# A change to a kernel

A Trainium2 kernel in raw Bass. Each change is traced through the code before it is run; then its result is given, and at the end why.

## The inputs

From the reference program:

~~~python
kernel_name = 'mk_conv_attn_hybrid_d2_conv_nchw256_r4_d4c63b'
~~~

The reference program's inputs, by name, type and shape:

~~~text
x: float32 [4, 64, 16, 16]
L0_conv_proj1_w: float32 [64, 64]
L0_conv_proj1_b: float32 [64]
L0_conv_conv0_w: float32 [64, 1, 5, 5]
L0_conv_conv0_b: float32 [64]
L0_conv_inproj_w: float32 [64, 64]
L0_conv_inproj_b: float32 [64]
L0_conv_dw_w: float32 [64, 1, 3, 3]
L0_conv_dw_b: float32 [64]
L0_conv_ln_g: float32 [64]
L0_conv_ln_b: float32 [64]
L0_conv_off_w: float32 [64, 144]
L0_conv_off_b: float32 [144]
L0_conv_mask_w: float32 [64, 72]
L0_conv_mask_b: float32 [72]
L0_conv_outproj_w: float32 [64, 64]
L0_conv_outproj_b: float32 [64]
L0_conv_conv_w: float32 [64, 64]
L0_conv_conv_b: float32 [64]
L0_conv_proj2_w: float32 [64, 64]
L0_conv_proj2_b: float32 [64]
L1_attn_att_w: float32 [192]
L1_attn_z_w: float32 [64, 128]
L1_attn_z_b: float32 [64]
L1_attn_r_w: float32 [64, 128]
L1_attn_r_b: float32 [64]
L1_attn_f_w: float32 [64, 128]
L1_attn_f_b: float32 [64]
L1_ffn_router_w: float32 [8, 64]
L1_ffn_w1: float32 [8, 64, 64]
L1_ffn_b1: float32 [8, 64]
L1_ffn_w2: float32 [8, 64, 64]
L1_ffn_b2: float32 [8, 64]
~~~

## The kernel

This version passes the check below. Parts that the changes do not touch are left out, as marked.

~~~python
from contextlib import ExitStack
import concourse.bass as bass
from concourse import mybir
ALU = mybir.AluOpType
ACT = mybir.ActivationFunctionType
AX_X = mybir.AxisListType.X
F32 = mybir.dt.float32
BF16 = mybir.dt.bfloat16
I32 = mybir.dt.int32
P = 128
B, C, H, W = 4, 64, 16, 16
BL = 2
BH = B // BL
HW = H * W
N = BL * HW
IT = HW // P
G, GC, K3 = 8, 8, 3
NPT = K3 * K3
XL = 4
XQ = W // XL
XG = XL * G
VW = XL * C
OM = 3 * G * NPT
E = 8
EP = E // 2
K5 = 5
UP, HP = W + 4, W + 2
VP = W + 4
VWX = XL + 4
PE5, DVE5 = 10, 10
PE3, DVE3 = 3, 3
AR = 3
MERGED = 4
WARM = 8, 4, 5, 6
QB = 4
PARTS = 3
FIELDS = [
    ("proj1", P), ("w5", 25), ("w3", 9), ("b_proj1", 1), ("b_conv0", 1), ("b_dw", 1), ("g_ln", 1), ("b_ln", 1),
    ("eps", 1), ("one", 1), ("minus_one", 1), ("b_proj2", 1), ("b_outproj", 1), ("b_conv", 1), ("wb", 1), ("wc", 1),
    ("b_z", 1), ("b_r", 1), ("b_f", 1), ("b1", EP), ("ident", P), ("wa", BH),
    ("ident2", C), ("center", P), ("mean", P),
    ("inproj", C), ("b_inproj", C), ("offmask", OM), ("b_offmask", OM),
    ("outproj_t", P), ("conv", P), ("proj2", P), ("proj2_t", P),
    ("zx", P), ("za", P), ("rx", P), ("ra", P), ("fx", P), ("fa", P),
    ("w1", EP * BH * P), ("w2", EP * C), ("router", BH * E), ("b2", C), ("pick", EP * P), ("rank", E),
    ("base", 2 * NPT * XL), ("grid", W),
]
COL = {}
# ... lines 49 to 52 left out
NCOL = _at
CUTS = [0, COL["ident2"][0], COL["inproj"][0], COL["outproj_t"][0], COL["w1"][0], NCOL]
def conv_attn_moe(nc, A_x, A_w, v_dram, out):
    ctx = ExitStack()
    with ctx:
        def sb(name, shape, dt=F32):
            return ctx.enter_context(nc.sbuf_tensor(name, shape, dt))
        def sem(name):
            return ctx.enter_context(nc.semaphore(name))
        wts = sb("wts", [P, NCOL])
        def w(name, a=0, b=None, p0=0, p1=P):
            at, width = COL[name]
            return wts[p0:p1, at + a:at + (width if b is None else b)]
        def half(bh):
            return bh * 64, bh * 64 + 64
# ... lines 68 to 106 left out
        prod = sb("prod", [P, BL, K5, K5, VW])
# ... lines 108 to 126 left out
        taken = {"prod": 0, "terms": 0}
        def late(*shape, place="prod"):
            size = 1
            for n in shape:
                size *= n
            whole = (prod[:, :, :, :, :].rearrange("p b y x c -> p b (y x c)") if place == "prod"
                     else terms[:, :, :, :, :].rearrange("p b x y c -> p b (x y c)"))
            assert taken[place] + size <= whole.shape[2]
            flat = whole[:, :, taken[place]:taken[place] + size]
            taken[place] += size
            return flat if len(shape) == 1 else flat.rearrange("p b (a n) -> p b a n", a=shape[0])
# ... lines 138 to 145 left out
        prT = late(BH, IT * HW)
# ... lines 147 to 154 left out
        sq2 = late(HW)
        lnv2 = late(HW)
        rstd2 = late(HW)
        sq3 = late(HW)
        lnv3 = late(HW, place="terms")
        rstd3 = late(HW, place="terms")
# ... lines 161 to 171 left out
        NT = IT * BH
# ... lines 173 to 194 left out
        ps = ctx.enter_context(nc.psum_tensor("ps", [P, BL * QB, 512], F32))
        def bank(bl, i):
            return ps[:, bl * QB + i, :]
# ... lines 198 to 238 left out
        ym_done = sem("ym_done")
        terms_done = sem("terms_done")
        over_done = sem("over_done")
        over_total = sem("over_total")
        far_set = sem("far_set")
        a5_done = sem("a5_done")
        prod_done = sem("prod_done")
        sum_done = sem("sum_done")
        samp_done = sem("samp_done")
        slow_done = sem("slow_done")
        side_terms_done = sem("side_terms_done")
        merge_done = sem("merge_done")
        last_merged = sem("last_merged")
        sT_done = sem("sT_done")
        sT_copied = sem("sT_copied")
        attn0_done = sem("attn0_done")
        zu_done = sem("zu_done")
        t0_done = sem("t0_done")
        t0_copied = sem("t0_copied")
        t0h_done = sem("t0h_done")
        sq2_done = sem("sq2_done")
        var2_done = sem("var2_done")
        ln2_done = sem("ln2_done")
        rstd2_done = sem("rstd2_done")
        xh_done = sem("xh_done")
        q_done = sem("q_done")
        xtok_done = sem("xtok_done")
        xtok_copied = sem("xtok_copied")
        acol_copied = sem("acol_copied")
        scores_done = sem("scores_done")
        smax_done = sem("smax_done")
        amax_done = sem("amax_done")
        nbias_done = sem("nbias_done")
        exp_done = sem("exp_done")
        prinv_done = sem("prinv_done")
        norm_done = sem("norm_done")
        pT_done = sem("pT_done")
        pT_copied = sem("pT_copied")
        att_done = sem("att_done")
        att_copied = sem("att_copied")
        gates_done = sem("gates_done")
        r_done = sem("r_done")
        z_done = sem("z_done")
        f_done = sem("f_done")
        rx_done = sem("rx_done")
        fz_done = sem("fz_done")
        gsum_done = sem("gsum_done")
        t2_done = sem("t2_done")
        d3_done = sem("d3_done")
        sq3_done = sem("sq3_done")
        var3_done = sem("var3_done")
        ln3_done = sem("ln3_done")
        rstd3_done = sem("rstd3_done")
        x2_done = sem("x2_done")
        base_done = sem("base_done")
# ... lines 294 to 315 left out
        def grid(ap):
            return ap.rearrange("p (y x) -> p y x", y=H)
        def tokens(tile, bl, bh, xl):
            p0, p1_ = half(bh)
            return tile[p0:p1_, bl, xl:HW:XL]
        def om_ps(bl):
            return ps[:, bl * QB + 2:bl * QB + 4, :].rearrange("p b (k c) -> p (b k) c", k=2)
        def off_ps(bl):
            return om_ps(bl)[:, :, 0:2 * NPT * G].rearrange("p x (q g) -> p q x g", g=G)
        def msk_ps(bl):
            return om_ps(bl)[:, :, 2 * NPT * G:OM].rearrange("p x (q g) -> p q x g", g=G)
        def points(ap):
            return ap.rearrange("p (q x g) -> p q x g", x=XL, g=G)
        def a5_rows(bl, first, last):
            i, at = (0, first) if first < AR else (1, first - AR)
            return bank(bl, i)[:, at * K5 * XG:(at + last - first) * K5 * XG].rearrange(
                "p (y x c) -> p y x c", x=K5, c=XG)
        block = ctx.enter_context(nc.Block())
        @block.sync
        def _(sp):
# ... lines 336 to 342 left out
            for bl in range(BL):
# ... lines 344 to 349 left out
                for dy in range(K5):
                    for bh in range(BH):
                        p0, p1_ = half(bh)
                        rows = bass.AP(v_dram.tensor, v_dram[BL * bh + bl, dy].offset,
                                       [[VP * C, H], [VW, XQ], [1, VWX * C]])
                        sp.dma_start(v_win[p0:p1_, bl, dy, :], rows).then_inc(v_windowed[bl], 16)
            for bl in range(BL):
                sp.wait_ge(res_done, bl + 1)
# ... lines 358 to 360 left out
        def _(pool):
# ... lines 362 to 372 left out
            def add_scaled(scaled, count, part, step, ready):
                for k in range(1, count):
                    for bl in range(BL):
                        pool.wait_ge(ready, BL * k + bl + 1)
                        if k > 1:
                            pool.wait_ge(step[bl], k - 1)
                        g.tensor_tensor(part[:, bl, :], scaled[:, bl, 0, :] if k == 1 else part[:, bl, :],
                                        scaled[:, bl, k, :], ALU.add).then_inc(step[bl], 1)
            add_scaled(scaled5, N5, part5, part5_step, scaled5_done)
            add_scaled(scaled3, N3, part3, part3_step, scaled3_done)
# ... lines 383 to 389 left out
                if i < PARTS - 1:
                    pool.wait_ge(b2_step, 2 * i + 1)
                    g.tensor_tensor(b2_rest[:, i, :], left, b2_parts[:, i, :], ALU.subtract).then_inc(b2_step, 1)
                    pool.wait_ge(b2_step, 2 * i + 2)
                    left = b2_rest[:, i, :]
            def side_terms(bl):
                pool.wait_ge(ym_done, bl + 1)
                pool.wait_ge(hats_done, 2 * bl + 2)
                g.tensor_tensor(terms[:, bl, K3 - 1, :, :], ym[:, bl, :, :],
                                hat[:, bl, K3 - 1, 0, :].unsqueeze(1).broadcast_to([P, K3, NPT * XG]),
                                ALU.mult).then_inc(side_terms_done, 1)
            def merge(bl):
                for dy in range(MERGED):
                    pool.wait_ge(prod_done, K5 * bl + dy + 1)
                    into = prod[:, bl, dy, 0:2, :]
                    g.tensor_tensor(into, into, prod[:, bl, dy, 3:5, :], ALU.add).then_inc(merge_done, 1)
                    if dy == 1:
                        pool.wait_ge(merge_done, (MERGED + 1) * bl + 2)
                        top = prod[:, bl, 0, 0:2, :]
                        g.tensor_tensor(top, top, into, ALU.add).then_inc(merge_done, 1)
            for bl in range(BL):
                side_terms(bl)
            for bl in range(BL):
                merge(bl)
                pool.wait_ge(far_set, bl + 1)
                is_far = pool.value_load(far[0:1, bl:bl + 1], min_val=0, max_val=1)
                with pool.If(is_far > 0):
                    pool.wait_ge(samp_done, bl + 1)
                    pos = s_pos[:, bl, :, :].rearrange("p c n -> p (c n)")
                    g.tensor_tensor(pos, hat[:, bl, 2, :, :].rearrange("p c n -> p (c n)"),
                                    hat[:, bl, 0, :, :].rearrange("p c n -> p (c n)"), ALU.subtract)
                    g.memset(s_out[:, :], 0.0)
                    pool.drain()
                    base = w("base").rearrange("p (q x) -> p q x", x=XL).unsqueeze(3).broadcast_to([P, 2 * NPT, XL, G])
                    g.tensor_tensor(points(pos), points(pos), base, ALU.add)
                    pool.drain()
                    g0 = COL["grid"][0]
                    def hats(dst, axis, coordinate):
                        at = wts[:, bass.ds(g0 + coordinate, 1)].broadcast_to([P, NPT * XG])
                        g.tensor_tensor(dst, s_pos[:, bl, axis, :], at, ALU.subtract)
                        pool.drain()
                        g.tensor_scalar(s_min[:, :], dst, 0.0, None, ALU.min)
                        pool.drain()
                        g.tensor_scalar(dst, dst, 0.0, None, ALU.max)
                        pool.drain()
                        g.tensor_tensor(dst, s_min[:, :], dst, ALU.subtract)
                        pool.drain()
                        g.tensor_scalar(dst, dst, 1.0, 0.0, ALU.add, ALU.max)
                        pool.drain()
# ... lines 439 to 470 left out
            for bl in range(BL):
                pool.wait_ge(x2_done, bl + 1)
                pool.wait_ge(t2_done, bl + 1)
                g.tensor_tensor(base_out[:, bl, :], t2[:, bl, :], x2[:, bl, :], ALU.add).then_inc(base_done, 1)
        @block.scalar
        def _(act):
            a = nc.scalar
            LN_EXP = "natural_log_exp_and_others"
# ... lines 479 to 489 left out
            def scale_taps(first, count, side, padded, weights, scaled, done):
                for k in range(count):
                    y0, x0 = (first + k) // side, (first + k) % side
                    for bl in range(BL):
                        a.activation(grid(scaled[:, bl, k, :]), padded[:, bl, y0:y0 + H, x0:x0 + W], ACT.Copy,
                                     scale=w(weights, first + k, first + k + 1)).then_inc(done, 1)
# ... lines 496 to 499 left out
            a.activation(b_oc[:, :], bank(0, 3)[:, P:P + 1], ACT.Identity, bias=w("b_conv"))
            a.activation(w2c[:, :], bank(0, 3)[:, 2 * P:3 * P], ACT.Copy).then_inc(combos_copied, 1)
            for bl in range(BL):
                act.wait_ge(h_ready, bl + 1)
                a.activation(grid(h_dense[:, bl, :]), hpad[:, bl, 1:1 + H, 1:1 + W], ACT.Copy).then_inc(h_copied, 1)
            scale_taps(PE3 + DVE3, N3, 3, hpad, "w3", scaled3, scaled3_done)
            a.activation(xb[:, :, :], x_in[:, :, :], ACT.Identity, bias=w("b_proj2")).then_inc(xb_ready, 1)
            def square(bl, src, dst, ready, done):
                act.wait_ge(ready, bl + 1)
                a.activation(dst[:, bl, :], src, ACT.Square).then_inc(done, 1)
            def inverse_std(bl, log, dst, ready, between, done):
                act.wait_ge(ready, bl + 1)
                at = HW if between is ln1_done else 0
                a.activation(log[:, bl, :], bank(bl, 1)[:, at:at + HW], ACT.Ln, bias=w("eps")).then_inc(between, 1)
                act.wait_ge(between, bl + 1)
                a.activation(dst[:, bl, :], log[:, bl, :], ACT.Exp, scale=-0.5).then_inc(done, 1)
            for bl in range(BL):
                act.wait_ge(v_done, bl + 1)
                a.activation(v_tok[:, bl, :], bank(bl, 0)[:, 0:VW], ACT.Copy).then_inc(v_copied, 1)
            for bl in range(BL):
                square(bl, bank(bl, 1)[:, 0:HW], sq, d1_done, sq1_done)
# ... lines 521 to 528 left out
            def hats(bl):
                act.wait_ge(off_done, bl + 1)
                a.activation(lg[:, bl, :, :].rearrange("p q (x g) -> p q x g", g=G), msk_ps(bl),
                             ACT.Copy).then_inc(lg_copied, 1)
                a.activation(points(o_abs[:, bl, :]), off_ps(bl), ACT.Abs).then_inc(abs_done, 1)
                hat_x = [points(hat[:, bl, k, :, :].rearrange("p c n -> p (c n)")) for k in range(K3)]
# ... lines 535 to 543 left out
            def over(bl):
                act.wait_ge(abs_done, bl + 1)
                a.activation(s_pos[:, bl, :, :].rearrange("p c n -> p (c n)"), o_abs[:, bl, :], ACT.Relu,
                             bias=w("minus_one"), accum_out=over_sum[:, bl:bl + 1]).then_inc(over_done, 1)
            def samples(bl):
                act.wait_ge(sT_done, bl + 1)
                a.activation(samp_t[:, bl, :].rearrange("p (q x) -> p x q", x=XL),
                             bank(bl, 0)[:, 0:HW].rearrange("p (x q) -> p x q", x=XL), ACT.Copy).then_inc(sT_copied, 1)
            def copy_tokens(bl):
                act.wait_ge(xtok_done, bl + 1)
                both_it = bank(bl, 2).rearrange("p (t c) -> p t c", t=IT)
                a.activation(a_col[:, bl, :, :], both_it[:, :, P:P + BH], ACT.Copy).then_inc(acol_copied, 1)
                a.activation(xh_tok[:, bl, :, :], both_it[:, :, 0:P], ACT.Copy).then_inc(xtok_copied, 1)
            def softmax_exp(bl):
                act.wait_ge(nbias_done, bl + 1)
                for bh in range(BH):
                    for it in range(IT):
                        a.activation(pr[:, bl, bh * IT + it, :], bank(bl, bh)[:, it * HW:(it + 1) * HW], ACT.Exp,
                                     bias=nbias[:, bl, it, bh:bh + 1],
                                     accum_out=prsum[:, bl, it, bh:bh + 1]).then_inc(exp_done, 1)
            def copy_turned(bl):
                act.wait_ge(pT_done, 2 * bl + 1)
                a.activation(prT[:, bl, 0, :], bank(bl, 3), ACT.Copy).then_inc(pT_copied, 1)
            def copy_att(bl):
                act.wait_ge(att_done, bl + 1)
                a.activation(att[:, bl, :], bank(bl, 0)[:, 0:HW], ACT.Copy).then_inc(att_copied, 1)
            def gates(bl):
                act.wait_ge(gates_done, 3 * bl + 1)
                a.activation(rt[:, bl, :], bank(bl, 1)[:, 0:HW], ACT.Tanh, bias=half_rf[:, 0:1],
                             scale=0.5).then_inc(r_done, 1)
                act.wait_ge(gates_done, 3 * bl + 2)
                a.activation(zt[:, bl, :], bank(bl, 2)[:, 0:HW], ACT.Tanh, bias=w("b_z")).then_inc(z_done, 1)
                act.wait_ge(gates_done, 3 * bl + 3)
                a.activation(ft[:, bl, :], bank(bl, 3)[:, 0:HW], ACT.Tanh, bias=half_rf[:, 1:2],
                             scale=0.5).then_inc(f_done, 1)
            hats(0)
            hats(1)
            over(0)
            over(1)
            samples(0)
            square(0, bank(0, 3)[:, 0:HW], sq2, t0_done, sq2_done)
            samples(1)
            inverse_std(0, lnv2, rstd2, var2_done, ln2_done, rstd2_done)
            copy_tokens(0)
            square(1, bank(1, 3)[:, 0:HW], sq2, t0_done, sq2_done)
            softmax_exp(0)
            inverse_std(1, lnv2, rstd2, var2_done, ln2_done, rstd2_done)
            a.preload_act_table_set("exp_and_others")
            copy_turned(0)
            copy_tokens(1)
            softmax_exp(1)
            copy_att(0)
            act.wait_ge(half_set, 2)
            gates(0)
            copy_turned(1)
            square(0, bank(0, 0)[:, 0:HW], sq3, d3_done, sq3_done)
            copy_att(1)
            gates(1)
            a.preload_act_table_set(LN_EXP)
            inverse_std(0, lnv3, rstd3, var3_done, ln3_done, rstd3_done)
            square(1, bank(1, 0)[:, 0:HW], sq3, d3_done, sq3_done)
            inverse_std(1, lnv3, rstd3, var3_done, ln3_done, rstd3_done)
            for bl in range(BL):
                act.wait_ge(rsub_done, bl + 1)
                a.activation(rexp[:, bl, :, :], rsub[:, bl, :, :], ACT.Exp).then_inc(rexp_done, 1)
            a.preload_act_table(ACT.Gelu)
            for ep in range(EP):
                for bl in range(BL):
                    act.wait_ge(hid_done, ep * BL + bl + 1)
                    a.activation(h_act[:, bl, ep, :].rearrange("p (b n) -> p b n", b=BH),
                                 ps[:, bl * QB:bl * QB + BH, 0:HW], ACT.Gelu,
                                 bias=w("b1", ep, ep + 1)).then_inc(gelu_done, 1)
        @block.vector
        def _(dve):
# ... lines 618 to 622 left out
            def taps(first, count, side, acc, padded, weights, bias, step, ready):
                for k in range(first, first + count):
                    for bl in range(BL):
                        src = padded[:, bl, k // side:k // side + H, k % side:k % side + W]
                        to = grid(acc[:, bl, :])
                        if k == first:
                            dve.wait_ge(ready, bl + 1)
                            v.tensor_scalar(to, src, w(weights, k, k + 1), w(bias), ALU.mult,
                                            ALU.add).then_inc(step[bl], 1)
                        else:
                            dve.wait_ge(step[bl], k - first)
                            v.scalar_tensor_tensor(out=to, in0=src, scalar=w(weights, k, k + 1), in1=to,
                                                   op0=ALU.mult, op1=ALU.add).then_inc(step[bl], 1)
            taps(PE5, DVE5, 5, acc5, upad, "w5", "b_conv0", acc5_step, u_ready)
            dve.wait_ge(pads_zero, 2)
            for bl in range(BL):
                dve.wait_ge(conv5_done, bl + 1)
                dve.wait_ge(acc5_step[bl], DVE5)
                v.tensor_tensor(hpad[:, bl, 1:1 + H, 1:1 + W], grid(bank(bl, 1)[:, 0:HW]), grid(acc5[:, bl, :]),
                                ALU.add).then_inc(h_ready, 1)
            taps(PE3, DVE3, 3, acc3, hpad, "w3", "b_dw", acc3_step, h_ready)
            for bl in range(BL):
                dve.wait_ge(rstd1_done, bl + 1)
                v.tensor_tensor(xn[:, bl, :], bank(bl, 1)[:, 0:HW], rstd[:, bl, :], ALU.mult).then_inc(xn_done, 1)
            def softmax(bl):
                dve.wait_ge(lg_copied, bl + 1)
                v.tensor_reduce(lmax[:, bl, :], lg[:, bl, :, :].rearrange("p q x -> p x q"), AX_X,
                                ALU.max).then_inc(lmax_done, 1)
                dve.wait_ge(lmax_done, bl + 1)
                v.tensor_tensor(lsub[:, bl, :, :], lg[:, bl, :, :],
                                lmax[:, bl, :].unsqueeze(1).broadcast_to([P, NPT, XG]),
                                ALU.subtract).then_inc(lsub_done, 1)
                if bl == 0:
                    dve.wait_ge(abs_done, bl + 1)
                    v.tensor_scalar(hat[:, bl, 1, :, :].rearrange("p c n -> p (c n)"), o_abs[:, bl, :], -1.0, 1.0,
                                    ALU.mult, ALU.add).then_inc(near_hat, 1)
            def window_terms(bl):
                dve.wait_ge(near_hat, bl + 1)
                dve.wait_ge(hats_done, 2 * bl + 2)
                dve.wait_ge(prob_done, bl + 1)
                v.tensor_tensor(ym[:, bl, :, :], hat[:, bl, :, 1, :],
                                prob[:, bl, :].unsqueeze(1).broadcast_to([P, K3, NPT * XG]),
                                ALU.mult).then_inc(ym_done, 1)
                dve.wait_ge(ym_done, bl + 1)
                for jx in range(K3 - 1):
                    v.tensor_tensor(terms[:, bl, jx, :, :], ym[:, bl, :, :],
                                    hat[:, bl, jx, 0, :].unsqueeze(1).broadcast_to([P, K3, NPT * XG]),
                                    ALU.mult).then_inc(terms_done, 1)
            def inverse_sum(bl):
                v.tensor_reduce(psum_p[:, bl, :], prob[:, bl, :].rearrange("p (q x) -> p x q", q=NPT), AX_X,
                                ALU.add).then_inc(psum_done, 1)
                dve.wait_ge(psum_done, bl + 1)
                v.reciprocal(rsum[:, bl, :], psum_p[:, bl, :]).then_inc(rsum_done, 1)
            def products(bl, dy):
                if dy == 0:
                    dve.wait_ge(v_windowed[bl], 16 * BH * K5)
                    dve.wait_ge(a5_done, bl + 1)
                row = v_win[:, bl, dy, 0:VW]
                win = bass.AP(row.tensor, row.offset, [list(row.ap[0]), [C, K5], [GC, XG], [1, GC]])
                v.tensor_tensor(prod[:, bl, dy, :, :].rearrange("p d (x c) -> p d x c", c=GC), win,
                                a5_rows(bl, dy, dy + 1)[:, 0].unsqueeze(3).broadcast_to([P, K5, XG, GC]),
                                ALU.mult).then_inc(prod_done, 1)
                if dy == K5 - 1:
                    dve.wait_ge(prod_done, K5 * (bl + 1))
                    into = prod[:, bl, dy, 0:2, :]
                    v.tensor_tensor(into, into, prod[:, bl, dy, 3:5, :], ALU.add).then_inc(last_merged, 1)
            def flags(bl):
                dve.wait_ge(over_total, bl + 1)
                v.tensor_scalar(far[:, bl:bl + 1], bank(bl, 2)[0:1, 0:1], 0.0, None, ALU.is_gt).then_inc(far_set, 1)
            def normalise(bl):
                dve.wait_ge(sum_done, bl + 1)
                dve.wait_ge(rsum_done, bl + 1)
                v.tensor_tensor(samp[:, bl, :].rearrange("p (x c) -> p x c", c=GC),
                                bank(bl, 2)[:, 0:VW].rearrange("p (x c) -> p x c", c=GC),
                                rsum[:, bl, :].unsqueeze(2).broadcast_to([P, XG, GC]), ALU.mult).then_inc(samp_done, 1)
            def gate_u(bl):
                dve.wait_ge(attn0_done, bl + 1)
                dve.wait_ge(u_ready, bl + 1)
                dve.wait_ge(combos_copied, 1)
                v.scalar_tensor_tensor(out=grid(zu[:, bl, :]), in0=grid(bank(bl, 2)[:, 0:HW]), scalar=b_oc[:, 0:1],
                                       in1=upad[:, bl, 2:2 + H, 2:2 + W], op0=ALU.add,
                                       op1=ALU.mult).then_inc(zu_done, 1)
            def copy_t0(bl):
                dve.wait_ge(t0_done, bl + 1)
                dve.wait_ge(xb_ready, 1)
                v.tensor_tensor(t0[:, bl, :], bank(bl, 0)[:, 0:HW], xb[:, bl, :], ALU.add).then_inc(t0_copied, 1)
            def normed2(bl):
                dve.wait_ge(rstd2_done, bl + 1)
                v.tensor_tensor(xh[:, bl, :], bank(bl, 3)[:, 0:HW], rstd2[:, bl, :], ALU.mult).then_inc(xh_done, 1)
                dve.wait_ge(xh_done, bl + 1)
                v.tensor_scalar(q[:, bl, :], xh[:, bl, :], w("wc"), w("wb"), ALU.mult, ALU.add).then_inc(q_done, 1)
            def score_max(bl):
                dve.wait_ge(scores_done, bl + 1)
                for bh in range(BH):
                    v.tensor_reduce(smax[:, bl, :, bh], bank(bl, bh).rearrange("p (t j) -> p t j", t=IT), AX_X,
                                    ALU.max).then_inc(smax_done, 1)
                dve.wait_ge(smax_done, BH * (bl + 1))
                dve.wait_ge(acol_copied, bl + 1)
                v.tensor_tensor(a_max[:, bl, :, :], smax[:, bl, :, :], a_col[:, bl, :, :],
                                ALU.add).then_inc(amax_done, 1)
                dve.wait_ge(amax_done, bl + 1)
                v.tensor_tensor(nbias[:, bl, :, :], a_col[:, bl, :, :], a_max[:, bl, :, :],
                                ALU.subtract).then_inc(nbias_done, 1)
            def t0_xh(bl):
                dve.wait_ge(t0_copied, bl + 1)
                dve.wait_ge(xh_done, bl + 1)
                v.scalar_tensor_tensor(out=t0h[:, bl, :], in0=xh[:, bl, :], scalar=0.5, in1=t0[:, bl, :], op0=ALU.mult,
                                       op1=ALU.add).then_inc(t0h_done, 1)
            def inverse_rows(bl):
                for bh in range(BH):
                    dve.wait_ge(exp_done, BH * IT * bl + IT * (bh + 1))
                    v.reciprocal(prinv[:, bl, :, bh], prsum[:, bl, :, bh]).then_inc(prinv_done, 1)
                    dve.wait_ge(prinv_done, BH * bl + bh + 1)
                    for it in range(IT):
                        v.tensor_scalar(norm[:, bl, bh * IT + it, :], w("ident"), prinv[:, bl, it, bh:bh + 1], None,
                                        ALU.mult).then_inc(norm_done, 1)
            def copy_turned(bl):
                dve.wait_ge(pT_done, 2 * bl + 2)
                v.tensor_copy(prT[:, bl, 1, :], bank(bl, 2)).then_inc(pT_copied, 1)
            def gated(bl):
                dve.wait_ge(r_done, bl + 1)
                v.scalar_tensor_tensor(out=rx_[:, bl, :], in0=rt[:, bl, :], scalar=0.5, in1=xh[:, bl, :], op0=ALU.mult,
                                       op1=ALU.mult).then_inc(rx_done, 1)
                dve.wait_ge(rx_done, bl + 1)
                dve.wait_ge(t0h_done, bl + 1)
                v.tensor_tensor(gsum[:, bl, :], rx_[:, bl, :], t0h[:, bl, :], ALU.add).then_inc(gsum_done, 1)
                dve.wait_ge(z_done, bl + 1)
                dve.wait_ge(f_done, bl + 1)
                v.scalar_tensor_tensor(out=fz_[:, bl, :], in0=ft[:, bl, :], scalar=1.0, in1=zt[:, bl, :], op0=ALU.add,
                                       op1=ALU.mult).then_inc(fz_done, 1)
                dve.wait_ge(fz_done, bl + 1)
                dve.wait_ge(gsum_done, bl + 1)
                v.scalar_tensor_tensor(out=t2[:, bl, :], in0=fz_[:, bl, :], scalar=0.5, in1=gsum[:, bl, :],
                                       op0=ALU.mult, op1=ALU.add).then_inc(t2_done, 1)
            def normed3(bl):
                dve.wait_ge(rstd3_done, bl + 1)
                v.tensor_tensor(x2[:, bl, :], bank(bl, 0)[:, 0:HW], rstd3[:, bl, :], ALU.mult).then_inc(x2_done, 1)
            softmax(0)
            window_terms(0)
            softmax(1)
            window_terms(1)
            products(0, 0)
            flags(0)
            products(0, 1)
            inverse_sum(0)
            products(0, 2)
            products(0, 3)
            flags(1)
            products(0, 4)
            products(1, 0)
            inverse_sum(1)
            products(1, 1)
            products(1, 2)
            normalise(0)
            products(1, 3)
            products(1, 4)
            gate_u(0)
            copy_t0(0)
            normalise(1)
            normed2(0)
            gate_u(1)
            score_max(0)
            copy_t0(1)
            t0_xh(0)
            normed2(1)
            inverse_rows(0)
            score_max(1)
            copy_turned(0)
            t0_xh(1)
            inverse_rows(1)
            gated(0)
            copy_turned(1)
            normed3(0)
            gated(1)
            normed3(1)
            def routed(build, *outside):
                for bl in range(BL):
                    for signal in outside:
                        dve.wait_ge(signal, bl + 1)
                    if steps[0]:
                        dve.wait_ge(route_step[bl], steps[0])
                    build(bl).then_inc(route_step[bl], 1)
                steps[0] += 1
            def over_e(t, bl):
                return t[:, bl, :].unsqueeze(2).broadcast_to([P, NT, E])
            def logits(bl):
                return bank(bl, 2)[:, 0:NT * E].rearrange("p (t e) -> p t e", e=E)
            steps = [0]
            rank = w("rank").unsqueeze(1).broadcast_to([P, NT, E])
            routed(lambda b: v.tensor_reduce(rmax[:, b, :], logits(b), AX_X, ALU.max), route_done)
            for bl in range(BL):
                dve.wait_ge(route_step[bl], 1)
                v.tensor_tensor(rsub[:, bl, :, :], logits(bl), over_e(rmax, bl), ALU.subtract).then_inc(rsub_done, 1)
            routed(lambda b: v.scalar_tensor_tensor(out=r1[:, b, :, :], in0=rsub[:, b, :, :], scalar=0.0, in1=rank,
                                                    op0=ALU.is_equal, op1=ALU.mult), rsub_done)
            routed(lambda b: v.tensor_reduce(k1[:, b, :], r1[:, b, :, :], AX_X, ALU.max))
            routed(lambda b: v.tensor_tensor(p1[:, b, :, :], rank, over_e(k1, b), ALU.is_equal))
            routed(lambda b: v.scalar_tensor_tensor(out=rest[:, b, :, :], in0=p1[:, b, :, :], scalar=-1e30,
# ... lines 821 to 856 left out
            for bl in range(BL):
                dve.wait_ge(y_done, (EP - 1) * BL + bl + 1)
                dve.wait_ge(base_done, bl + 1)
                v.tensor_tensor(res[:, bl, :], bank(bl, 3)[:, 0:HW], base_out[:, bl, :], ALU.add).then_inc(res_done, 1)
        @block.tensor
        def _(pe):
            def mm(out_, lhsT, rhs, start=True, stop=True):
                return nc.tensor.matmul(out_, lhsT, rhs, start=start, stop=stop, skip_group_check=True)
            def keep_warm(n, into):
                for _ in range(n):
                    mm(into, idle[:, 0:P], idle[:, :])
# ... lines 868 to 928 left out
            def window_weights(bl):
                pe.wait_ge(v_copied, bl + 1)
                pe.wait_ge(xn_done, bl + 1)
                for jx in range(K3):
                    if jx < K3 - 1:
                        pe.wait_ge(terms_done, (K3 - 1) * bl + jx + 1)
                    else:
                        pe.wait_ge(side_terms_done, bl + 1)
                    for jy in range(K3):
                        term = terms[:, bl, jx, jy, :].rearrange("p (i j c) -> p j i c", i=K3, j=K3)
                        cut = AR - jy
                        last = mm(a5_rows(bl, jy, AR)[:, :, jx:jx + K3, :], w("ident"), term[:, 0:cut],
                                  jx == 0 and jy == 0, jx == K3 - 1 and jy == K3 - 1)
                        if jy:
                            last = mm(a5_rows(bl, AR, AR + jy)[:, :, jx:jx + K3, :], w("ident"), term[:, cut:K3],
                                      jx == 0 and jy == 1, jx == K3 - 1 and jy == K3 - 1)
                last.then_inc(a5_done, 1)
            def flags(bl):
                pe.wait_ge(over_done, bl + 1)
                pe.wait_ge(hats_done, 2 * bl + 2)
                mm(bank(bl, 2)[0:1, 0:1], over_sum[:, bl:bl + 1], w("one")).then_inc(over_total, 1)
            def window_sum(bl, dy):
                if dy == 0:
                    pe.wait_ge(far_set, bl + 1)
                pe.wait_ge(prod_done, K5 * bl + dy + 1)
                if dy < MERGED:
                    pe.wait_ge(merge_done, (MERGED + 1) * bl + max(dy + 2, 3))
                else:
                    pe.wait_ge(last_merged, bl + 1)
                for dx in range(2 if dy == 1 else 0, 3):
                    last = mm(bank(bl, 2)[:, 0:VW], w("ident"), prod[:, bl, dy, dx, :],
                              dy == 0 and dx == 0, dy == K5 - 1 and dx == 2)
                if dy == K5 - 1:
                    last.then_inc(sum_done, 1)
            def to_channels(bl):
                pe.wait_ge(samp_done, bl + 1)
                pe.wait_ge(slow_done, bl + 1)
                for xl in range(XL):
                    for bh in range(BH):
                        p0, p1_ = half(bh)
                        last = mm(bank(bl, 0)[p0:p1_, xl * 64:xl * 64 + 64], samp[p0:p1_, bl, xl * C:(xl + 1) * C],
                                  w("ident2", p0=p0, p1=p1_))
                last.then_inc(sT_done, 1)
            def shortcut(bl):
                pe.wait_ge(xb_ready, 1)
                mm(bank(bl, 3)[:, 0:HW], w("center"), xb[:, bl, :], True, False)
            def project(bl):
                pe.wait_ge(sT_copied, bl + 1)
                mm(bank(bl, 2)[:, 0:HW], w_oc[:, :], samp_t[:, bl, :]).then_inc(attn0_done, 1)
            def close_l0(bl):
                pe.wait_ge(zu_done, bl + 1)
                mm(bank(bl, 3)[:, 0:HW], w2c[:, :], zu[:, bl, :], False, True)
                mm(bank(bl, 0)[:, 0:HW], w("proj2"), zu[:, bl, :]).then_inc(t0_done, 1)
            def variance(bl, tile, ready, done):
                pe.wait_ge(ready, bl + 1)
                mm(bank(bl, 1)[:, 0:HW], w("mean"), tile[:, bl, :]).then_inc(done, 1)
            def scores(bl, it):
                if it == 0:
                    pe.wait_ge(q_done, bl + 1)
                    pe.wait_ge(t0_copied, bl + 1)
                for m in range(2):
                    for bh in range(BH):
                        p0, p1_ = half(bh)
                        o0, o1 = half(m)
                        c0 = it * P + m * 64
                        last = mm(bank(bl, bh)[o0:o1, it * HW:(it + 1) * HW], q[p0:p1_, bl, c0:c0 + 64],
                                  xh[p0:p1_, bl, :])
                if it == IT - 1:
                    last.then_inc(scores_done, 1)
            def token_major(bl):
                pe.wait_ge(xh_done, bl + 1)
                at = COL["ident"][0]
                for it in range(IT):
                    last = mm(bank(bl, 2)[:, it * HW:it * HW + P + BH], xh[:, bl, it * P:(it + 1) * P],
                              wts[:, at:at + P + BH])
                last.then_inc(xtok_done, 1)
            def turn(bl):
                for bh in range(BH):
                    pe.wait_ge(norm_done, BH * IT * bl + IT * (bh + 1))
                    if bh:
                        pe.wait_ge(xtok_copied, bl + 1)
                    for it in range(IT):
                        for jt in range(IT):
                            c0 = jt * HW + it * P
                            last = mm(bank(bl, 3 - bh)[:, c0:c0 + P], pr[:, bl, bh * IT + it, jt * P:(jt + 1) * P],
                                      norm[:, bl, bh * IT + it, :])
                    last.then_inc(pT_done, 1)
                mm(bank(bl, 1)[:, 0:HW], w("rx"), xh[:, bl, :], True, False)
            def attend(bl):
                pe.wait_ge(pT_copied, 2 * bl + 2)
                for jt in range(IT):
                    for bh in range(BH):
                        p0, p1_ = half(bh)
                        last = mm(bank(bl, 0)[p0:p1_, 0:HW], xh_tok[:, bl, jt, p0:p1_],
                                  prT[:, bl, bh, jt * HW:(jt + 1) * HW], jt == 0, jt == IT - 1)
                last.then_inc(att_done, 1)
                mm(bank(bl, 2)[:, 0:HW], w("zx"), xh[:, bl, :], True, False)
                mm(bank(bl, 3)[:, 0:HW], w("fx"), xh[:, bl, :], True, False)
            def gates(bl):
                pe.wait_ge(att_copied, bl + 1)
                for i, name in enumerate(("ra", "za", "fa")):
                    mm(bank(bl, 1 + i)[:, 0:HW], w(name), att[:, bl, :], False, True).then_inc(gates_done, 1)
            def centre3(bl):
                pe.wait_ge(cenh_set, 1)
                pe.wait_ge(gsum_done, bl + 1)
                mm(bank(bl, 0)[:, 0:HW], w("center"), gsum[:, bl, :], True, False)
                pe.wait_ge(fz_done, bl + 1)
                mm(bank(bl, 0)[:, 0:HW], cenh[:, :], fz_[:, bl, :], False, True).then_inc(d3_done, 1)
            keep_warm(WARM[3], bank(1, 0))
            window_weights(0)
            flags(0)
            window_weights(1)
            shortcut(0)
            for dy in range(K5):
                window_sum(0, dy)
                if dy == 0:
                    flags(1)
                    shortcut(1)
            window_sum(1, 0)
            window_sum(1, 1)
            to_channels(0)
            window_sum(1, 2)
            project(0)
            window_sum(1, 3)
            close_l0(0)
            window_sum(1, 4)
            to_channels(1)
            variance(0, sq2, sq2_done, var2_done)
            project(1)
            scores(0, 0)
            scores(0, 1)
            close_l0(1)
            token_major(0)
            variance(1, sq2, sq2_done, var2_done)
            turn(0)
            scores(1, 0)
            scores(1, 1)
            token_major(1)
            attend(0)
            gates(0)
            turn(1)
            centre3(0)
            attend(1)
            variance(0, sq3, sq3_done, var3_done)
            gates(1)
            centre3(1)
            variance(1, sq3, sq3_done, var3_done)
            def route(bl):
                pe.wait_ge(x2_done, bl + 1)
                for it in range(IT):
                    last = mm(bank(bl, 2)[:, it * BH * E:(it + 1) * BH * E], x2[:, bl, it * P:(it + 1) * P], w("router"))
                last.then_inc(route_done, 1)
            def hidden(ep, bl):
                if ep:
                    pe.wait_ge(gelu_done, (ep - 1) * BL + bl + 1)
                for bh in range(BH):
                    at = (ep * BH + bh) * P
                    last = mm(bank(bl, bh)[:, 0:HW], w("w1", at, at + P), x2[:, bl, :])
                last.then_inc(hid_done, 1)
            def turn_comb(bl):
                pe.wait_ge(pick_set, 2)
                pe.wait_ge(comb_done, bl + 1)
                turned = bank(bl, 2).bitcast(BF16)
                for bh in range(BH):
                    for it in range(IT):
                        c0 = bh * HW + it * P
                        last = nc.tensor.transpose(
                            turned[0:PARTS * E, c0:c0 + P],
                            cparts[:, bl, it * BH + bh, :, :].rearrange("p a e -> p (a e)"), ident_b[:, :])
                last.then_inc(combT_done, 1)
            def bias2(bl):
                pe.wait_ge(b2_step, 2 * PARTS - 1)
                pe.wait_ge(combT_copied, bl + 1)
                for i in range(PARTS):
                    for bh in range(BH):
                        p0, p1_ = half(bh)
                        mm(bank(bl, 3)[p0:p1_, 0:HW], b2_parts[:, i, :], comb_t[:, bl, bh * HW:(bh + 1) * HW],
                           i == 0, False)
            def spread(ep, bl):
                if ep:
                    pe.wait_ge(hcmb_done, (ep - 1) * BL + bl + 1)
                mm(bank(bl, 2), pick_b[:, ep * P:(ep + 1) * P], comb_t[:, bl, :]).then_inc(spread_done, 1)
# ... lines 1111 to 1132 left out
def _packed(i):
    import numpy as np
    def both(a):
        return np.concatenate([a, a], 0)
    def diag(a):
        out = np.zeros((P, P), np.float32)
        out[:C, :C] = a
        out[C:, C:] = a
        return out
    def sides(a):
        out = np.zeros((2, C, 2, a.shape[1]), np.float32)
        out[0, :, 0] = a
        out[1, :, 1] = a
        return out.reshape(P, -1)
    def top(a):
        out = np.zeros((P, a.shape[1]), np.float32)
        out[:a.shape[0]] = a
        return out
# ... lines 1151 to 1176 left out
    def order(off, mask):
        off = off.reshape(-1, G, NPT, 2).transpose(0, 3, 2, 1).reshape(-1, 2 * NPT * G)
        mask = mask.reshape(-1, G, NPT).transpose(0, 2, 1).reshape(-1, NPT * G)
        return np.concatenate([off, mask], 1)
# ... lines 1181 to 1192 left out
    f["b2"] = top(np.tile(g[FF + "b2"], (PARTS, 1)))
# ... lines 1194 to 1201 left out
    f["rank"] = np.tile(E - np.arange(E, dtype=np.float32), (P, 1))
    f["base"] = base.reshape(P, -1)
    f["grid"] = np.tile(np.arange(W, dtype=np.float32), (P, 1))
# ... lines 1205 to 1207 left out
def kernel(**inputs):
# ... lines 1209 to 1217 left out
    A_x = nc.dram_tensor("in_x", (P, N), F32, kind="ExternalInput").ap()
    A_w = nc.dram_tensor("in_w", (P, NCOL), F32, kind="ExternalInput").ap()
    v_dram = nc.dram_tensor("v_padded", (B, VP, VP, C), F32, kind="Internal").ap()
    out = nc.dram_tensor("out_0", (P, N), F32, kind="ExternalOutput").ap()
# ... lines 1222 to 1226 left out
~~~

## The check

Each version is built for the chip and then run in the instruction-level simulator with its race detector on. The run must end, and the outputs must be finite and agree with the reference within bounds. A version can fail by a data race, a semaphore race, a deadlock, NaN or inf, wrong values, a read of memory that it has not written, or a refusal by the build. The simulator fills memory that was never written with NaN and refuses most reads of bytes that still belong to an earlier tile.

## Change 1, to the kernel above

~~~diff
--- before.py
+++ after.py
@@ -30,8 +30,8 @@
 PE5, DVE5 = 10, 10
 PE3, DVE3 = 3, 3
 AR = 3
-MERGED = 4
-WARM = 8, 4, 5, 6
+MERGED = 5, 4
+WARM = 8, 4, 5, 6, 2
 QB = 4
 PARTS = 3
 FIELDS = [
@@ -248,7 +248,6 @@
         slow_done = sem("slow_done")
         side_terms_done = sem("side_terms_done")
         merge_done = sem("merge_done")
-        last_merged = sem("last_merged")
         sT_done = sem("sT_done")
         sT_copied = sem("sT_copied")
         attn0_done = sem("attn0_done")
@@ -399,14 +398,10 @@
                                 hat[:, bl, K3 - 1, 0, :].unsqueeze(1).broadcast_to([P, K3, NPT * XG]),
                                 ALU.mult).then_inc(side_terms_done, 1)
             def merge(bl):
-                for dy in range(MERGED):
+                for dy in range(MERGED[bl]):
                     pool.wait_ge(prod_done, K5 * bl + dy + 1)
                     into = prod[:, bl, dy, 0:2, :]
                     g.tensor_tensor(into, into, prod[:, bl, dy, 3:5, :], ALU.add).then_inc(merge_done, 1)
-                    if dy == 1:
-                        pool.wait_ge(merge_done, (MERGED + 1) * bl + 2)
-                        top = prod[:, bl, 0, 0:2, :]
-                        g.tensor_tensor(top, top, into, ALU.add).then_inc(merge_done, 1)
             for bl in range(BL):
                 side_terms(bl)
             for bl in range(BL):
@@ -584,25 +579,25 @@
             square(0, bank(0, 3)[:, 0:HW], sq2, t0_done, sq2_done)
             samples(1)
             inverse_std(0, lnv2, rstd2, var2_done, ln2_done, rstd2_done)
-            copy_tokens(0)
             square(1, bank(1, 3)[:, 0:HW], sq2, t0_done, sq2_done)
-            softmax_exp(0)
             inverse_std(1, lnv2, rstd2, var2_done, ln2_done, rstd2_done)
             a.preload_act_table_set("exp_and_others")
-            copy_turned(0)
+            copy_tokens(0)
+            softmax_exp(0)
             copy_tokens(1)
             softmax_exp(1)
-            copy_att(0)
             act.wait_ge(half_set, 2)
-            gates(0)
-            copy_turned(1)
-            square(0, bank(0, 0)[:, 0:HW], sq3, d3_done, sq3_done)
-            copy_att(1)
-            gates(1)
+            for bl in range(BL):
+                copy_turned(bl)
+            for bl in range(BL):
+                copy_att(bl)
+            for bl in range(BL):
+                gates(bl)
             a.preload_act_table_set(LN_EXP)
-            inverse_std(0, lnv3, rstd3, var3_done, ln3_done, rstd3_done)
-            square(1, bank(1, 0)[:, 0:HW], sq3, d3_done, sq3_done)
-            inverse_std(1, lnv3, rstd3, var3_done, ln3_done, rstd3_done)
+            for bl in range(BL):
+                square(bl, bank(bl, 0)[:, 0:HW], sq3, d3_done, sq3_done)
+            for bl in range(BL):
+                inverse_std(bl, lnv3, rstd3, var3_done, ln3_done, rstd3_done)
             for bl in range(BL):
                 act.wait_ge(rsub_done, bl + 1)
                 a.activation(rexp[:, bl, :, :], rsub[:, bl, :, :], ACT.Exp).then_inc(rexp_done, 1)
@@ -682,10 +677,6 @@
                 v.tensor_tensor(prod[:, bl, dy, :, :].rearrange("p d (x c) -> p d x c", c=GC), win,
                                 a5_rows(bl, dy, dy + 1)[:, 0].unsqueeze(3).broadcast_to([P, K5, XG, GC]),
                                 ALU.mult).then_inc(prod_done, 1)
-                if dy == K5 - 1:
-                    dve.wait_ge(prod_done, K5 * (bl + 1))
-                    into = prod[:, bl, dy, 0:2, :]
-                    v.tensor_tensor(into, into, prod[:, bl, dy, 3:5, :], ALU.add).then_inc(last_merged, 1)
             def flags(bl):
                 dve.wait_ge(over_total, bl + 1)
                 v.tensor_scalar(far[:, bl:bl + 1], bank(bl, 2)[0:1, 0:1], 0.0, None, ALU.is_gt).then_inc(far_set, 1)
@@ -766,8 +757,8 @@
             products(0, 1)
             inverse_sum(0)
             products(0, 2)
+            flags(1)
             products(0, 3)
-            flags(1)
             products(0, 4)
             products(1, 0)
             inverse_sum(1)
@@ -779,22 +770,21 @@
             gate_u(0)
             copy_t0(0)
             normalise(1)
+            gate_u(1)
             normed2(0)
-            gate_u(1)
-            score_max(0)
             copy_t0(1)
-            t0_xh(0)
             normed2(1)
-            inverse_rows(0)
-            score_max(1)
-            copy_turned(0)
-            t0_xh(1)
-            inverse_rows(1)
-            gated(0)
-            copy_turned(1)
-            normed3(0)
-            gated(1)
-            normed3(1)
+            for bl in range(BL):
+                score_max(bl)
+                t0_xh(bl)
+            for bl in range(BL):
+                inverse_rows(bl)
+            for bl in range(BL):
+                copy_turned(bl)
+            for bl in range(BL):
+                gated(bl)
+            for bl in range(BL):
+                normed3(bl)
             def routed(build, *outside):
                 for bl in range(BL):
                     for signal in outside:
@@ -951,13 +941,12 @@
                 if dy == 0:
                     pe.wait_ge(far_set, bl + 1)
                 pe.wait_ge(prod_done, K5 * bl + dy + 1)
-                if dy < MERGED:
-                    pe.wait_ge(merge_done, (MERGED + 1) * bl + max(dy + 2, 3))
-                else:
-                    pe.wait_ge(last_merged, bl + 1)
-                for dx in range(2 if dy == 1 else 0, 3):
+                merged = dy < MERGED[bl]
+                if merged:
+                    pe.wait_ge(merge_done, MERGED[0] * bl + dy + 1)
+                for dx in range(3 if merged else K5):
                     last = mm(bank(bl, 2)[:, 0:VW], w("ident"), prod[:, bl, dy, dx, :],
-                              dy == 0 and dx == 0, dy == K5 - 1 and dx == 2)
+                              dy == 0 and dx == 0, dy == K5 - 1 and dx == (2 if merged else K5 - 1))
                 if dy == K5 - 1:
                     last.then_inc(sum_done, 1)
             def to_channels(bl):
@@ -1038,41 +1027,41 @@
             window_weights(0)
             flags(0)
             window_weights(1)
-            shortcut(0)
+            flags(1)
+            for bl in range(BL):
+                shortcut(bl)
             for dy in range(K5):
                 window_sum(0, dy)
-                if dy == 0:
-                    flags(1)
-                    shortcut(1)
             window_sum(1, 0)
             window_sum(1, 1)
             to_channels(0)
             window_sum(1, 2)
             project(0)
             window_sum(1, 3)
+            window_sum(1, 4)
             close_l0(0)
-            window_sum(1, 4)
             to_channels(1)
             variance(0, sq2, sq2_done, var2_done)
             project(1)
+            keep_warm(WARM[4], bank(1, 1))
+            close_l0(1)
             scores(0, 0)
+            variance(1, sq2, sq2_done, var2_done)
             scores(0, 1)
-            close_l0(1)
             token_major(0)
-            variance(1, sq2, sq2_done, var2_done)
-            turn(0)
             scores(1, 0)
             scores(1, 1)
             token_major(1)
-            attend(0)
-            gates(0)
-            turn(1)
-            centre3(0)
-            attend(1)
-            variance(0, sq3, sq3_done, var3_done)
-            gates(1)
-            centre3(1)
-            variance(1, sq3, sq3_done, var3_done)
+            for bl in range(BL):
+                turn(bl)
+            for bl in range(BL):
+                attend(bl)
+            for bl in range(BL):
+                gates(bl)
+            for bl in range(BL):
+                centre3(bl)
+            for bl in range(BL):
+                variance(bl, sq3, sq3_done, var3_done)
             def route(bl):
                 pe.wait_ge(x2_done, bl + 1)
                 for it in range(IT):
~~~

### Trace

1. Hunks in order, no judgement.
 - `MERGED` becomes `5, 4`; `WARM` gains a fifth entry, 2.
 - `last_merged` is removed.
 - Pool `merge` uses `MERGED[bl]` and drops the `top` add; this touches `prod` and `merge_done`.
 - ACT: `copy_tokens(0)` and `softmax_exp(0)` move after `inverse_std(1)`. The later stages become per-stage loops over `bl`: `copy_turned`, `copy_att`, `gates`, sq3 squares, third inverse.
 - DVE: `products` loses the last merge, and `flags(1)` moves one product earlier. `gate_u(1)` precedes `normed2(0)`. The attention stages become loops.
 - PE `window_sum`: new wait values and `dx` ranges, bank(bl,2).
 - PE order: `flags(1)` and both shortcuts come early, `window_sum(1,4)` precedes `close_l0(0)`, and `keep_warm` goes into bank(1,1). `turn`, `attend`, `gates`, `centre3` and `variance` become loops.

2. Merge arithmetic. With merging, columns 3:5 are added into 0:2, and PE sums `range(3)`: all five dx once. Without it, `range(K5)` sums all five. Row 1 formerly skipped dx 0 and 1 because `top` held them; both the add and the skip are gone, so nothing is lost or doubled. The stop flag lands at (0,4,dx 2) and (1,4,dx 4).

3. Counts of `merge_done`. bl 0 gives 1..5; waits are 1..5. bl 1 gives 6..9; waits are `5*1 + dy + 1` = 6, 7, 8, 9. (1,4) waits only `prod_done` 10, which products(1,4) supplies. No printed wait names `last_merged` any more.

4. Pool order. `merge(0)` needs `prod_done` 5, then `far_set` 1. If far, Pool waits `samp_done` 1. That needs normalise(0), which follows products(1,2), which needs `a5_done` 2. Both side terms are already issued by Pool, so this closes. The body of the slow branch is partly left out.

5. Early flags. PE `flags(1)` waits `over_done` 2 and `hats_done` 4, all from ACT entries before `samples(0)`, so no cycle. It writes bank(1,2), whose offset and mask reads by ACT precede `over(1)`; `shortcut(1)` then writes bank(1,3) behind the same waits. DVE `flags(1)` waits `over_total` 2, independent of window_sum. window_sum(1,0) still waits `far_set` 2 before overwriting bank(1,2).

6. New warm matmuls into bank(1,1). Is `a5_rows(1,3..4)` still being read there? `project(1)` waited `sT_copied` 2, which follows `samp_done` 2, `sum_done` 2 and `prod_done` 10, so the DVE readers are finished. `variance(1)` later starts fresh with start=True. `shortcut(1)`'s partial sum is in bank(1,3), and by the Trainium skill's PSUM page a start clears bits only in its own bank, so the sum survives.

7. Middle of the chain.
 - `variance(0)` gets `sq2_done` 1, ACT `samples(1)` gets `sT_done` 2, and `project(1)` follows.
 - DVE gate_u(1) then gives `zu_done` 2 and close_l0(1) proceeds.
 - normed2(0) gives `q_done` 1 for scores(0,0).
 - `variance(1)` needs square(1), which needs `t0_done` 2, already issued by close_l0(1).
 - Scores into bank(0,1) follow `q_done` 1, hence `rstd2_done` 1, so the Ln read there is over.
 - score_max(0) needs `acol_copied` 1, from copy_tokens(0) after `xtok_done` 1; ACT has nothing circular before it.
 - score_max(1) needs `acol_copied` 2; ACT passes softmax_exp(0) on `nbias_done` 1, then copies after `xtok_done` 2. No deadlock.

8. Turned probabilities. Two engines increment one semaphore: ACT has `a.activation(prT[:, bl, 0, :], ...).then_inc(pT_copied, 1)`, DVE has `v.tensor_copy(prT[:, bl, 1, :], bank(bl, 2)).then_inc(pT_copied, 1)`. PE has `pe.wait_ge(pT_copied, 2 * bl + 2)`. Does value 2 mean ACT(0) plus DVE(0)?
 Before the change, PE ran attend(0) before turn(1). ACT(1) needs `pT_done` 3 and DVE(1) needs 4, both from turn(1). Only the two copies of bl 0 could then reach 2.

9. After the change PE runs turn(0), turn(1), attend(0).
 - turn(0) sets `pT_done` to 2.
 - inverse_rows(1) on DVE gives `norm_done` 6, so turn(1) with bh 0 sets `pT_done` to 3.
 - ACT, having done copy_turned(0), has copy_turned(1) directly behind it, needing only 3; `pT_copied` can read 2 from ACT alone.
 - DVE still has `norm_done` 7 and 8 and then copy_turned(0) to do.
 - turn(1) with bh 1 waits `norm_done` 8, which comes before DVE's copy on that queue and says nothing about its completion.

 Does another wait close it? attend(0) has only the `pT_copied` wait; turn(1)'s `xtok_copied` 2 and `norm_done` 8 both predate the DVE copy. No printed line does.

10. Consequence. attend(0) may read `prT[:, 0, 1, :]` before DVE writes it. Its `zx` matmul may start writing bank(0,2) while DVE reads it, which the PSUM page of the Trainium skill calls a collision. attend(1) waits 4, the full total, and is sound. The primary defect is that the wait for 2 can be met by different pairs of increments.

11. Remaining places.
 - gates(0) on PE waits `att_copied` 1, centre3 waits gsum and fz, and variance(0) waits `sq3_done` 1. Each of these semaphores has one incrementing engine.
 - bank(bl,1) is rewritten by variance only after the r tanh read, through `gsum_done`.
 - The third Ln follows the `LN_EXP` preload, and Tanh and Exp follow the exp set. No further fault appears.

12. Weighing. Merge counts, warm matmuls and queue orders close. The ambiguous `pT_copied` wait stays open and is structural, although in one particular timing both copies of bl 0 may land first with right numbers. The forecast is a semaphore race at attend(0), with the data race on `prT` as its effect.

Verdict before the run: it fails with a semaphore race (chance of passing: 17 in 100).

### Result

The version failed with a semaphore race.

~~~text
SemaphoreRace: Activation (I-515) increments semaphore 177:pT_copied from 2 to 3 and is not ordered after PE (I-1231)'s wait for it >= 2, which can be met by DVE (I-753) (incremented it to 2) and also by this update: on hardware the wait may pass after either.
~~~

## Trying a fix

Step 9 found this: Activation I-515 is `copy_turned(1)`, raising `pT_copied` from 2 to 3; DVE I-753 raised it to 2; PE I-1231 is the wait of `attend(0)`. Each engine's copy needs a count of its own.

~~~diff
--- before.py
+++ after.py
@@ -274,4 +274,5 @@
         pT_done = sem("pT_done")
         pT_copied = sem("pT_copied")
+        pT_moved = sem("pT_moved")
         att_done = sem("att_done")
         att_copied = sem("att_copied")
@@ -730,5 +731,5 @@
             def copy_turned(bl):
                 dve.wait_ge(pT_done, 2 * bl + 2)
-                v.tensor_copy(prT[:, bl, 1, :], bank(bl, 2)).then_inc(pT_copied, 1)
+                v.tensor_copy(prT[:, bl, 1, :], bank(bl, 2)).then_inc(pT_moved, 1)
             def gated(bl):
                 dve.wait_ge(r_done, bl + 1)
@@ -1005,5 +1006,6 @@
                 mm(bank(bl, 1)[:, 0:HW], w("rx"), xh[:, bl, :], True, False)
             def attend(bl):
-                pe.wait_ge(pT_copied, 2 * bl + 2)
+                pe.wait_ge(pT_copied, bl + 1)
+                pe.wait_ge(pT_moved, bl + 1)
                 for jt in range(IT):
                     for bh in range(BH):
~~~

Each semaphore now has one incrementing engine, so its second increment is ordered after the first, which `attend(0)` counted. Both halves of `prT` and the reads of bank(0,2) and bank(0,3) are then finished. The new semaphore takes the place of the removed `last_merged`, so the total matches the passing kernel. A later fault among the looped stages or in left-out lines remains possible, but the printed waits there close. Chance of passing: 90 in 100.

The patched version passed the check.

The run confirms that a count for each engine removes the race and that no other fault shows in this check; the patched version was not run on a chip. It cures the fault: `attend(0)` waits for the same two copies as intended, and the regrouped stages stay. That I-515 is `copy_turned(1)` is likely, since the message gives no operands. The printed lines show no other place to mend.

## Why change 1 failed

The deciding rule comes from the message: a wait that different increments can meet may pass after either.

In the kernel before the change, `attend(0)` preceded `turn(1)` on PE, so `pT_done` could not reach 3 before that wait, and the two copies of bl 0 alone could meet it.

A chip could be harmed (not run): `attend(0)` could read an uncopied `prT[:, 0, 1, :]`. Its `zx` matmul could also write bank(0,2) while DVE reads it.

The trace in hindsight. The forecast before the first run was right. Steps 8 and 9 decided it and hold. The first run confirms the ambiguous wait. It reported the order in which DVE made the value 2, so the stale read and the bank(0,2) overlap of step 10 were not observed. The patched version closes both, through the separate `pT_moved` count. The slow branch in step 4 rests partly on left-out lines, as it says.

To carry over. When work of two batches is regrouped stage by stage, recheck each semaphore that two engines increment: if one engine's next-batch increment is now ordered neither after the wait for the first batch nor after all the increments which that wait is meant to count, the count no longer says which copies finished.
